# Gate-bias broadcast moved from a DMA to TensorE and ScalarE, router-weight store moved to the sync queue, softmax reciprocals placed in a reused tile

A Trainium2 kernel in raw Bass, reviewed for correctness before it was run.

## The reference

~~~python
import numpy as np
import jax
import jax.numpy as jnp
def _softmax(x, axis=-1):
    return jax.nn.softmax(x, axis=axis)
def _gelu(x):
    return jax.nn.gelu(x, approximate=True)
def _silu(x):
    return jax.nn.silu(x)
def _sigmoid(x):
    return jax.nn.sigmoid(x)
def _layernorm(x, axis=-1, eps=1e-05):
    m = jnp.mean(x, axis=axis, keepdims=True)
    v = jnp.var(x, axis=axis, keepdims=True)
    return (x - m) / jnp.sqrt(v + eps)
def _scatter_add(tgt, idx, src, axis=0):
    return tgt.at[idx].add(src)
def _segment_sum(src, seg, n):
    return jax.ops.segment_sum(src, seg, n)
kernel_name = 'mk_metaformer_d1_conv_nhwc1024_r4_d81d26'
def setup_inputs(seed: int=0):
    np.random.seed(seed)
    _w = jnp.asarray
    def _rec_inputs():
        import jax
        import jax.numpy as jnp
        _gk = jax.random.key(seed)
        x = -0.000125 + 0.9999 * jax.random.normal(jax.random.fold_in(_gk, 1), (1, 64, 32, 256), jnp.float32)
        return x
    x = _rec_inputs()
    def _L0_conv_setup():
        import jax, jax.numpy as jnp
        import numpy as np
        H = 8
        EPS = 1e-05
        def _ln(x, g, b):
            m = jnp.mean(x, axis=-1, keepdims=True)
            v = jnp.mean((x - m) ** 2, axis=-1, keepdims=True)
            return (x - m) * jax.lax.rsqrt(v + EPS) * g + b
        key = jax.random.key(seed)
        B, d_m, n, L, p_d = (1, 64, 32, 256, 32)
        ks = jax.random.split(key, 12)
        s = 0.02
        return {'msa': jax.random.normal(ks[0], (B, d_m, n, L), jnp.float32), 'pairs': jax.random.normal(ks[1], (B, n, n, p_d), jnp.float32), 'ln_m_g': jnp.ones((d_m,), jnp.float32), 'ln_m_b': jnp.zeros((d_m,), jnp.float32), 'ln_p_g': jnp.ones((p_d,), jnp.float32), 'ln_p_b': jnp.zeros((p_d,), jnp.float32), 'Wq': jax.random.normal(ks[2], (d_m, d_m), jnp.float32) * s, 'Wk': jax.random.normal(ks[3], (d_m, d_m), jnp.float32) * s, 'Wv': jax.random.normal(ks[4], (d_m, d_m), jnp.float32) * s, 'Wg': jax.random.normal(ks[5], (d_m, d_m), jnp.float32) * s, 'bg': jnp.zeros((d_m,), jnp.float32), 'Wb': jax.random.normal(ks[6], (p_d, H), jnp.float32) * s, 'Wo': jax.random.normal(ks[7], (d_m, d_m), jnp.float32) * s, 'bo': jnp.zeros((d_m,), jnp.float32)}
    _L0_conv_all = _L0_conv_setup()
    _L0_conv_in = {k: v for k, v in _L0_conv_all.items() if k in ('pairs', 'ln_m_g', 'ln_m_b', 'ln_p_g', 'ln_p_b', 'Wq', 'Wk', 'Wv', 'Wg', 'bg', 'Wb', 'Wo', 'bo')}
    del _L0_conv_all
    def _L0_ffn_setup():
        import jax, jax.numpy as jnp
        import numpy as np
        TOP_K = 2
        key = jax.random.key(seed)
        ks = jax.random.split(key, 8)
        B, S, D, I, E = (4, 512, 256, 512, 8)
        scale = 0.02
        return {'hidden_states': jax.random.normal(ks[0], (B, S, D), dtype=jnp.float32), 'router_w': jax.random.normal(ks[1], (D, E), dtype=jnp.float32) * scale, 'router_b': jnp.zeros((E,), dtype=jnp.float32), 'gate_w': jax.random.normal(ks[2], (E, D, I), dtype=jnp.float32) * scale, 'gate_b': jnp.zeros((E, I), dtype=jnp.float32), 'up_w': jax.random.normal(ks[3], (E, D, I), dtype=jnp.float32) * scale, 'up_b': jnp.zeros((E, I), dtype=jnp.float32), 'down_w': jax.random.normal(ks[4], (E, I, D), dtype=jnp.float32) * scale, 'down_b': jnp.zeros((E, D), dtype=jnp.float32)}
    _L0_ffn_all = _L0_ffn_setup()
    _L0_ffn_in = {k: v for k, v in _L0_ffn_all.items() if k in ('router_w', 'router_b', 'gate_w', 'gate_b', 'up_w', 'up_b', 'down_w', 'down_b')}
    del _L0_ffn_all
    return {'x': x, 'L0_conv_pairs': _L0_conv_in['pairs'], 'L0_conv_ln_m_g': _L0_conv_in['ln_m_g'], 'L0_conv_ln_m_b': _L0_conv_in['ln_m_b'], 'L0_conv_ln_p_g': _L0_conv_in['ln_p_g'], 'L0_conv_ln_p_b': _L0_conv_in['ln_p_b'], 'L0_conv_Wq': _L0_conv_in['Wq'], 'L0_conv_Wk': _L0_conv_in['Wk'], 'L0_conv_Wv': _L0_conv_in['Wv'], 'L0_conv_Wg': _L0_conv_in['Wg'], 'L0_conv_bg': _L0_conv_in['bg'], 'L0_conv_Wb': _L0_conv_in['Wb'], 'L0_conv_Wo': _L0_conv_in['Wo'], 'L0_conv_bo': _L0_conv_in['bo'], 'L0_ffn_router_w': _L0_ffn_in['router_w'], 'L0_ffn_router_b': _L0_ffn_in['router_b'], 'L0_ffn_gate_w': _L0_ffn_in['gate_w'], 'L0_ffn_gate_b': _L0_ffn_in['gate_b'], 'L0_ffn_up_w': _L0_ffn_in['up_w'], 'L0_ffn_up_b': _L0_ffn_in['up_b'], 'L0_ffn_down_w': _L0_ffn_in['down_w'], 'L0_ffn_down_b': _L0_ffn_in['down_b']}
def reference(x, L0_conv_pairs, L0_conv_ln_m_g, L0_conv_ln_m_b, L0_conv_ln_p_g, L0_conv_ln_p_b, L0_conv_Wq, L0_conv_Wk, L0_conv_Wv, L0_conv_Wg, L0_conv_bg, L0_conv_Wb, L0_conv_Wo, L0_conv_bo, L0_ffn_router_w, L0_ffn_router_b, L0_ffn_gate_w, L0_ffn_gate_b, L0_ffn_up_w, L0_ffn_up_b, L0_ffn_down_w, L0_ffn_down_b):
    import jax
    import jax.numpy as jnp
    def _L0_conv_ref(msa, pairs, ln_m_g, ln_m_b, ln_p_g, ln_p_b, Wq, Wk, Wv, Wg, bg, Wb, Wo, bo):
        import jax, jax.numpy as jnp
        import numpy as np
        H = 8
        EPS = 1e-05
        def _ln(x, g, b):
            m = jnp.mean(x, axis=-1, keepdims=True)
            v = jnp.mean((x - m) ** 2, axis=-1, keepdims=True)
            return (x - m) * jax.lax.rsqrt(v + EPS) * g + b
        B, d_m, n, L = msa.shape
        dh = d_m // H
        sqrt_c = jnp.sqrt(jnp.asarray(dh, msa.dtype))
        x = _ln(jnp.transpose(msa, (0, 3, 2, 1)), ln_m_g, ln_m_b)
        p = _ln(pairs, ln_p_g, ln_p_b)
        bias = jnp.transpose(jnp.einsum('bijc,ch->bijh', p, Wb), (0, 3, 1, 2))[:, None]
        def heads(y):
            return jnp.transpose(y.reshape(B, L, n, H, dh), (0, 1, 3, 2, 4))
        q = heads(x @ Wq)
        k = heads(x @ Wk)
        v = heads(x @ Wv)
        g = jax.nn.sigmoid(heads(x @ Wg + bg))
        scores = jnp.einsum('blhnd,blhmd->blhnm', q, k) / sqrt_c + bias
        w = jax.nn.softmax(scores, axis=-1)
        attn = g * jnp.einsum('blhnm,blhmd->blhnd', w, v)
        attn = jnp.transpose(attn, (0, 1, 3, 2, 4)).reshape(B, L, n, d_m)
        out = attn @ Wo + bo
        return jnp.transpose(out, (0, 3, 2, 1))
    def _L0_ffn_ref(hidden_states, router_w, router_b, gate_w, gate_b, up_w, up_b, down_w, down_b):
        import jax, jax.numpy as jnp
        import numpy as np
        TOP_K = 2
        B, S, D = hidden_states.shape
        E = router_w.shape[1]
        x = hidden_states.reshape(-1, D)
        T = x.shape[0]
        logits = x @ router_w + router_b
        probs = jax.nn.softmax(logits, axis=-1)
        top_v, top_i = jax.lax.top_k(probs, TOP_K)
        top_v = top_v / jnp.sum(top_v, axis=-1, keepdims=True)
        weights = jnp.zeros((T, E), dtype=x.dtype).at[jnp.arange(T)[:, None], top_i].set(top_v)
        gate = jnp.einsum('td,edi->eti', x, gate_w) + gate_b[:, None, :]
        up = jnp.einsum('td,edi->eti', x, up_w) + up_b[:, None, :]
        h = jax.nn.silu(gate) * up
        expert_out = jnp.einsum('eti,eid->etd', h, down_w) + down_b[:, None, :]
        y = jnp.einsum('te,etd->td', weights, expert_out)
        return y.reshape(B, S, D)
    def _gn(v, G=32, eps=1e-05):
        B_, H_, W_, C_ = v.shape
        g = v.reshape(B_, H_, W_, G, C_ // G)
        m = jnp.mean(g, axis=(1, 2, 4), keepdims=True)
        s = jnp.var(g, axis=(1, 2, 4), keepdims=True)
        return ((g - m) / jnp.sqrt(s + eps)).reshape(v.shape)
    def _ln_c(v, eps=1e-06):
        m = jnp.mean(v, axis=-1, keepdims=True)
        s = jnp.var(v, axis=-1, keepdims=True)
        return (v - m) / jnp.sqrt(s + eps)
    def _ln_t(v, eps=1e-05):
        m = jnp.mean(v, axis=-1, keepdims=True)
        s = jnp.var(v, axis=-1, keepdims=True)
        return (v - m) / jnp.sqrt(s + eps)
    def _to_tokens(v):
        B_, H_, W_, C_ = v.shape
        return v.reshape(B_, H_ * W_, C_)
    def _from_tokens(t, like):
        return t.reshape(like.shape)
    x = x + _L0_conv_ref(_ln_c(x), L0_conv_pairs, L0_conv_ln_m_g, L0_conv_ln_m_b, L0_conv_ln_p_g, L0_conv_ln_p_b, L0_conv_Wq, L0_conv_Wk, L0_conv_Wv, L0_conv_Wg, L0_conv_bg, L0_conv_Wb, L0_conv_Wo, L0_conv_bo)
    t = _to_tokens(x)
    t = t + _L0_ffn_ref(_ln_t(t), L0_ffn_router_w, L0_ffn_router_b, L0_ffn_gate_w, L0_ffn_gate_b, L0_ffn_up_w, L0_ffn_up_b, L0_ffn_down_w, L0_ffn_down_b)
    x = _from_tokens(t, x)
    return x
_drawn_inputs = setup_inputs
def setup_inputs(seed=0):
    import zlib
    import numpy as np
    out = dict(_drawn_inputs(seed))
    spreads = {'L0_conv_ln_m_g': (1.0, 0.6),
     'L0_conv_ln_m_b': (0.0, 0.8),
     'L0_conv_ln_p_g': (1.0, 0.6),
     'L0_conv_ln_p_b': (0.0, 0.8),
     'L0_conv_bg': (0.0, 0.8),
     'L0_conv_bo': (0.0, 0.1),
     'L0_ffn_router_b': (0.0, 0.1),
     'L0_ffn_gate_b': (0.0, 0.8),
     'L0_ffn_up_b': (0.0, 0.8),
     'L0_ffn_down_b': (0.0, 0.1)}
    factors = {'L0_conv_pairs': 8.0,
     'L0_conv_Wq': 8.0,
     'L0_conv_Wk': 8.0,
     'L0_conv_Wv': 8.0,
     'L0_conv_Wg': 8.0,
     'L0_conv_Wb': 8.0,
     'L0_conv_Wo': 8.0,
     'L0_ffn_gate_w': 3.21,
     'L0_ffn_up_w': 3.181,
     'L0_ffn_down_w': 3.036}
    for name, (base, spread) in spreads.items():
        noise = np.random.default_rng([zlib.crc32(name.encode()), seed]).standard_normal(out[name].shape)
        drawn = base * np.exp(spread * noise) if base else spread * noise
        out[name] = jnp.asarray(drawn.astype(out[name].dtype))
    for name, factor in factors.items():
        out[name] = (out[name] * factor).astype(out[name].dtype)
    return out
~~~

## The kernel before

This version passed the check below.

Parts that the change does not touch are left out, as marked.

~~~python
import concourse.bass as bass
from concourse import mybir
from contextlib import ExitStack
D_MODEL = 64
N_SEQ = 32
L_COL = 256
HEADS = 8
D_HEAD = D_MODEL // HEADS
P_DIM = 32
EXPERTS = 8
FF = 512
P = 128
N_HALF = N_SEQ // 2
QUADS = N_HALF // 4
L_HALF = L_COL // 2
GROUP = 4
CHUNK = 16
PAIR = 2 * CHUNK
PAIRS = L_COL // PAIR
TOK = CHUNK * N_SEQ
VCOL = D_HEAD + 1
Q_SCALE = float(D_HEAD) ** -0.5
TOKENS = D_MODEL * N_SEQ
TILES = TOKENS // P
TOP_K = 2
SLOTS = P
BLOCKS = (TOKENS * TOP_K + EXPERTS * (SLOTS - 1)) // SLOTS
BODY = (BLOCKS - 3) // 4
W_EXP = 2 * 2 * FF + (FF // P) * L_COL
W_PIECE = W_EXP // 3
ASSIGN = TILES * TOP_K
PIECES = 4
PIECE = ASSIGN // PIECES
ROW = L_COL + EXPERTS
EPS_COL = 1e-6
EPS_TOK = 1e-5
def build(nc, x, pairs, ln_m_g, ln_m_b, ln_p_g, ln_p_b, Wq, Wk, Wv, Wg, bg, Wb, Wo, bo,
          router_w, router_b, gate_w, gate_b, up_w, up_b, down_w, down_b, out):
    fp32, fp16, i32 = mybir.dt.float32, mybir.dt.float16, mybir.dt.int32
    ALU, ACT, AX = mybir.AluOpType, mybir.ActivationFunctionType, mybir.AxisListType
    ctx = ExitStack()
    with ctx:
        def sb(name, shape, dt=fp32):
            return ctx.enter_context(nc.sbuf_tensor(name, shape, dt))
        def sem(name):
            return ctx.enter_context(nc.semaphore(name))
        x_rows = sb("x_rows", [P, N_HALF, L_COL])
        z_stack = sb("z_stack", [P, L_COL, N_SEQ], fp16)
        w_exp = sb("w_exp", [P, EXPERTS * 2 * W_EXP], fp16)
        w_stage = sb("w_stage", [P, 3, W_PIECE])
        kq = sb("kq", [P, GROUP * TOK + 2 * TOK])
        z_two = sb("z_two", [P, 2, PAIR * N_SEQ], fp16)
        s_exp = sb("s_exp", [P, 2, 2, TOK])
        e_t = sb("e_t", [P, 2, 2, TOK])
        v_t = sb("v_t", [P, 2, 8 * HEADS * GROUP * VCOL])
        gate = sb("gate", [P, 2, 2 * 4 * D_MODEL])
        g_pre = sb("g_pre", [P, 2 * 4 * D_MODEL])
        att_n = sb("att_n", [P, 4, 2, D_MODEL])
        att_t = sb("att_t", [P, TOK])
        v_flat = v_t[:].rearrange("p a b -> p (a b)")
        proj, att = (kq[:, (GROUP + i) * TOK:(GROUP + i + 1) * TOK] for i in range(2))
        q_hi, q_lo, k_hi, k_lo = (z_two[:, i, TOK * k:TOK * (k + 1)] for i in range(2) for k in range(2))
        ident = sb("ident", [P, P])
        ident_h = sb("ident_h", [P, P], fp16)
        ones_h = sb("ones_h", [P, P], fp16)
        w_hi = sb("w_hi", [P, 4 * D_MODEL], fp16)
        w_lo = sb("w_lo", [P, 4 * D_MODEL], fp16)
        bias_t = sb("bias_t", [64, 2 * P], fp16)
        pick = sb("pick", [64, P], fp16)
        head_mask = sb("head_mask", [P, GROUP])
        kb_head = sb("kb_head", [P, GROUP])
        small = sb("small", [P, 218])
        tok_s = sb("tok_s", [P, 2, 4, 32])
        pair_c = sb("pair_c", [P, 64])
        small_i = sb("small_i", [P, 2], i32)
        maxes = sb("maxes", [P, 2, 2 * CHUNK])
        rden = sb("rden", [P, 2, 32])
        wo_half2 = sb("wo_half2", [P, 2, D_MODEL])
        center = gate[:, 1, 0:P]
        before = k_lo[:, 384:512]
        banks = ctx.enter_context(nc.psum_tensor("bank", [P, 8, 512], fp32))
        bank = [banks[:, i, :] for i in range(8)]
        order = (0, 2, 1, 3)
        stages = [(h, q) for h in range(2) for q in order]
        stacked = [bank[k] for k in range(QUADS)] + [bank[6 + k % 2] for k in range(QUADS)]
        et_flat = e_t[:].rearrange("p a b c -> p (a b c)")
        se_flat = s_exp[:].rearrange("p a b c -> p (a b c)")
        k_exp = kq[:, 0:GROUP * TOK].rearrange("p (h t) -> p h t", h=GROUP)
        q_sb = [kq[:, GROUP * TOK + TOK * i:GROUP * TOK + TOK * (i + 1)] for i in range(2)]
        z_pair = [z_two[:, i, :] for i in range(2)]
        qe_words = kq[:, 0:GROUP * TOK]
        ve_flat = v_flat[:, 8 * TOK:]
# ... lines 93 to 97 left out
        x_col = [[t[:, n, :] for n in range(4)] for t in x_col]
        x_col.append([t[:, L_COL * n:L_COL * (n + 1)] for t in (gate[:, 0, :], att_t) for n in range(2)])
        squares = [se_flat[:, TOK * k:TOK * (k + 1)] for k in range(QUADS)]
        z_tok = [kq[:, TOK * k:TOK * (k + 1)] for k in range(QUADS)]\
            + [et_flat[:, TOK * k:TOK * (k + 1)] for k in range(QUADS)]
        z_parts = [spare[0][:, TOK * k:TOK * (k + 1)] for k in range(6)]\
            + [z_words[:, TOK * k:TOK * (k + 1)] for k in range(2)]
        z_parts = [z.bitcast(fp16).rearrange("p (t s d) -> p t s d", t=8, s=2) for z in z_parts]
        w_raw = par_flat[:, 0:256]
        w_fold = par_flat[:, 256:512]
        pr = [spare[1][:, 256 * i:256 * (i + 1)].rearrange("p (i c) -> p i c", c=P_DIM) for i in range(2)]
        pair_g, pair_b = pair_c[:, 0:1], pair_c[:, 1:2]
        wb_sb = pair_c[:, 2:10]
        pair_mv = pair_c[:, 16:32].rearrange("p (j s) -> p j s", s=2)
        pair_sd, pair_r, pair_t = (pair_c[:, 32 + 8 * i:40 + 8 * i] for i in range(3))
        eps_col, eps_tok = pair_c[:, 12:13], pair_c[:, 13:14]
        bn_pair = g_pre[:, 320:368].rearrange("p (j s) -> p j s", s=6)
        bn = g_pre[:, 0:96].rearrange("p (n s) -> p n s", s=6)
        bn2 = g_pre[:, 128:320].rearrange("p (n s) -> p n s", s=12)
        mv = small[:, 0:32].rearrange("p (n s) -> p n s", s=2)
        neg_mean = g_pre[:, 96:112]
        g_col, b_col, bo_col, bg_col, qb_col, kb_col, vb_col, gb_col = (small[:, 144 + i:145 + i] for i in range(8))
        v_tile = [v_t[:, i, :].rearrange("p (t h b c) -> p t h b c", t=8, h=HEADS, b=GROUP) for i in range(2)]
        N_TABLES = 13
        N_CONST, N_PAR, N_CENTER, N_ONES, N_PREP = 10, 18, 7, 2 + 2 * 4, 1 + 1 + 1 + 1 + 2
        var_col, sd_col, rs_col, tmp_col = (small[:, 32 + 16 * i:48 + 16 * i] for i in range(4))
        sd_tok = small[:, 96:112]
        sum_tok, sd_all, rs_tok, tmp_tok = ([tok_s[:, h, i, :] for h in range(2)] for i in range(4))
        rw_sb = small[:, 192:208].rearrange("p (c e) -> p c e", c=2)
        rb_row = small[:, 208:216]
        spare_row = small[:, 216:217]
        minus_mean = gate[:, 1, P:2 * P]
        wo_half = g_pre[:, 128:192]
        z_flat = z_stack[:].rearrange("p l n -> p (l n)")
        z_stack_v = z_stack[:].rearrange("p (a l) (h n) -> p a l h n", a=2, h=2)
        xn = z_stack[:].rearrange("p l n -> p (l n)").bitcast(fp32).rearrange("p (n l) -> p n l", n=N_HALF)
        gate_b_all = x_rows[:].rearrange("p n l -> p (n l)")
        up_b_all = v_flat[:, 0:EXPERTS * FF]
        down_b_all = et_flat
        x_t = [[half[:, TOK * k:TOK * k + TOK] for k in range(4)] for half in (qe_words, se_flat)]
        ws_flat = w_stage[:].rearrange("p k w -> p (k w)")
        def two(flat, at, size, dt=None, parts=None):
# ... lines 140 to 144 left out
            return out2
        xg = two(ws_flat, 0, ROW)
        x_hi = two(ve_flat, 0, P, fp16, 2)
        x_lo = two(ve_flat, 256, P, fp16, 2)
        y_sum = two(ws_flat, 1024, L_COL)
        yw = two(ws_flat, 1536, L_COL)
        h_sb = two(ws_flat, 2048, FF)
        g_sum = two(se_flat, 0, FF)
        g_silu = two(se_flat, 1024, FF)
        u_sum = [proj, att]
        h_hi = two(qe_words, 0, FF // 2, fp16, 4)
        h_lo = two(qe_words, 512, FF // 2, fp16, 4)
        r_place = se_flat.bitcast(fp16).rearrange("p (c t a) -> p c t a", c=PIECES, a=PIECE)
        r_values = gate[:].rearrange("p a b -> p (a b)")[:, 400:].bitcast(fp16).rearrange("p (t a) -> p t a", a=ASSIGN)
        r_dense, r_share = (ws_flat[:, 2048 + 128 * i:2048 + 128 * (i + 1)].rearrange("p (n e) -> p n e", n=TILES)
                            for i in range(2))
        r_iota128 = att_t[:, 0:128].bitcast(i32)
# ... lines 162 to 200 left out
                count[0] += 1
                eng.wait_ge(signal, count[0])
                return count[0]
            return step
        names = """
            const_p const_v z_in0 z_in1 dve_step x_in0 x_in1 x_in2 x_in3 par_in pairs_in pair_par_in r_in
            w_in0 w_in1 w_in2 w_prep ones_ready pair_v pool_pair root_out table_loaded
            stats_ready mean_ready negm_ready xcol_dve xcol_act cen_ready sq_ready sum_ready pair_stats
            ztok_ready zhi_ready zlo_pool zlo_dve ztr_ready zst_act zst_dve
            pe_prep pe_bias vec_copied bias_high bias_copied
            q_ps k_ps v_ps g_ps s_ps av_ps at_ps wo_ps
            q_ready k_ready max_ready sub_ready exp_ready et_ready v_ready
            rden_ready norm_ready gate_ready gate_one gated_ready x1_ready w_hi_done w_hi_pool w_lo_done
            rw_ready rt_ps rt_sb logit_ps lt_ready lt_ps rs_ready xn_act xn_pool rows_out x1_out
            route_p sel_ready route_ps shift_ready prob_ready den_ready wfirst_ready w_ready
            dense_out values_ready place_ready tab_ps gather_ready tables_ready bias_rows up_rows zero_ready pad_out
            x_got0 x_got1 share_ready xt_ps xh_ready xl_ready gu_ps gadd_ready silu_ready uadd_ready
            h_ready ht_ps hh_ready hl_ready y_ps yadd_ready y_ready y_landed0 y_landed1 landed_ready""".split()
        s = {n: sem(n) for n in names}
        token_rows = nc.dram_tensor("token_rows", (TOKENS, ROW), fp32, kind="Internal").ap()
        r_view = token_rows.rearrange("(d h n) l -> h d n l", h=2, n=N_HALF)
        block = ctx.enter_context(nc.Block())
        x_view = x[0].rearrange("d (h n) l -> h d n l", h=2)
        @block.sync
        def _(sp):
            for q in range(QUADS):
                for h in range(2):
                    sp.dma_start(x_rows[64 * h:64 * h + 64, 4 * q:4 * q + 4, :],
                                 x_view[h, :, 4 * q:4 * q + 4, :]).then_inc(s[f"x_in{q}"], 16)
            for h in range(2):
                rows = slice(64 * h, 64 * h + 64)
                for k, w in enumerate((Wq, Wk, Wv, Wg)):
                    sp.dma_start(w_raw[rows, 64 * k:64 * k + 64], w).then_inc(s["par_in"], 16)
                for col, v in ((g_col, ln_m_g), (b_col, ln_m_b), (bo_col, bo), (bg_col, bg)):
                    sp.dma_start(col[rows, :], v.rearrange("(d a) -> d a", a=1)).then_inc(s["par_in"], 16)
                sp.dma_start(wo_half[rows, :], Wo).then_inc(s["par_in"], 16)
            sp.dma_start(rw_sb, router_w.rearrange("(c p) e -> p c e", p=P)).then_inc(s["r_in"], 16)
            sp.dma_start(rb_row, router_b.partition_broadcast(P)).then_inc(s["r_in"], 16)
            def load_weights(e):
                parts = (gate_w[e].rearrange("(c p) i -> p c i", p=P), up_w[e].rearrange("(c p) i -> p c i", p=P),
                         down_w[e].rearrange("(c p) l -> p c l", p=P))
                for k in range(3):
                    if e >= 1:
                        if k < 2:
                            sp.wait_ge(s["w_hi_done"], 2 * (e - 1) + k + 1)
                        sp.wait_ge(s["w_lo_done"], 3 * (e - 1) + k + 1)
                    c = 2 if k < 2 else 4
                    sp.dma_start(w_stage[:, k, :].rearrange("p (c i) -> p c i", c=c),
                                 parts[k]).then_inc(s[f"w_in{k}"], 16)
            def copy_tokens(j):
                if j == 4:
                    sp.wait_ge(s["zst_dve"], 3)
                    sp.wait_ge(s["zst_act"], QUADS + 1)
                if j >= 4:
# ... lines 255 to 266 left out
            o_view = out[0:TOKENS, :].rearrange("(d h n) l -> h d n l", h=2, n=N_HALF)
            up_rows = up_b.rearrange("e i -> (e i)")
            for part in range(2):
                if part == 1:
                    sp.wait_ge(s["av_ps"], 2 * PAIRS)
                    for k in range(2):
                        half = slice(EXPERTS * FF // 2 * k, EXPERTS * FF // 2 * (k + 1))
                        sp.dma_start(up_b_all[:, half], up_rows[half].partition_broadcast(P)).then_inc(s["up_rows"], 16)
                sp.wait_ge(s["x1_ready"], 1 + PAIRS // 2 * (part + 1))
                cols = slice(L_HALF * part, L_HALF * (part + 1))
                for h in range(2):
                    sp.dma_start(o_view[h, :, :, cols], x_rows[64 * h:64 * h + 64, :, cols])\
                        .then_inc(s["x1_out"], 16)
            sp.wait_ge(s["zero_ready"], 1)
            sp.dma_start(out[TOKENS:TOKENS + SLOTS, :], ws_flat[:, 0:L_COL]).then_inc(s["pad_out"], 16)
            sp.dma_start(down_b_all, down_b.rearrange("e l -> (e l)").partition_broadcast(P)).then_inc(s["bias_rows"], 16)
            for part in range(2):
                if part == 0:
                    sp.wait_ge(s["xn_act"], TILES // 2)
                else:
                    sp.wait_ge(s["xn_act"], TILES - 4)
                    sp.wait_ge(s["xn_pool"], 4)
                tiles = slice(TILES // 2 * part, TILES // 2 * (part + 1))
                for h in range(2):
                    sp.dma_start(r_view[h, :, tiles, 0:L_COL], xn[64 * h:64 * h + 64, tiles, :])\
                        .then_inc(s["rows_out"], 16)
            sp.wait_ge(s["x1_out"], 64)
            sp.wait_ge(s["rt_ps"], 2 * (TILES // 4))
            sp.dma_start(gate_b_all, gate_b.rearrange("e i -> (e i)").partition_broadcast(P)).then_inc(s["bias_rows"], 16)
            sp.wait_ge(s["x1_out"], 64)
            sp.wait_ge(s["pad_out"], 16)
            for i in range(2):
                sp.wait_ge(s[f"y_landed{i}"], 16 * ((BLOCKS + 1 - i) // 2))
        @block.gpsimd
        def _(pool):
            const = steps(pool, s["const_p"])
            def eye(t):
                const(pool.memset(t, 0.0))
                const(pool.affine_select(out=t, in_=t, compare_op=ALU.not_equal, fill=1.0, base=0,
                                         pattern=[[-1, t.shape[1]]], channel_multiplier=1))
            eye(ident[:])
            eye(ident_h[:])
            for h in range(2):
                rows = pick[32 * h:32 * h + 32, :].rearrange("p (u n) -> p u n", u=4)
# ... lines 311 to 314 left out
            const(pool.iota(small_i[:, 0:1], pattern=[[0, 1]], base=0, channel_multiplier=1))
            mean_b = pair_mv[:, :, 0:1].broadcast_to([P, 8, P_DIM])
            rstd_b = pair_r.unsqueeze(2).broadcast_to([P, 8, P_DIM])
            pair = steps(pool, s["pool_pair"])
            pool.wait_ge(s["pair_stats"], 16)
# ... lines 320 to 398 left out
            for n in range(TILES - 4, TILES):
                pool.tensor_scalar(xn[:, n, :], x_rows[:, n, :], mv[:, n, 0:1], rs_col[:, n:n + 1],
                                   ALU.subtract, ALU.mult).then_inc(s["xn_pool"], 1)
            pool.wait_ge(s["prob_ready"], 1)
            pool.tensor_scalar(r_den, r_exp, 1.0, None, ALU.add).then_inc(s["den_ready"], 1)
# ... lines 404 to 412 left out
            pool.wait_ge(s["rows_out"], 64)
            pool.wait_ge(s["dense_out"], 32)
            pool.wait_ge(s["x1_out"], 64)
            pool.wait_ge(s["pad_out"], 16)
            pool.wait_ge(s["gather_ready"], 1)
            def gather(b):
                if b >= 2:
# ... lines 420 to 442 left out
        def _(pe):
            def keep_warm(count, free_bank=bank[7]):
                for _ in range(count):
                    pe.matmul(free_bank[:], ident_h[:], ones_h[:].unsqueeze(1).broadcast_to([P, 4, P]),
# ... lines 447 to 602 left out
            keep_warm(12, bank[3])
            scores(0, 0, first=True)
            pe.wait_ge(s["ztok_ready"], 2 * QUADS)
            values(0, z)
            gates(0, z)
            for k in range(QUADS, 2 * QUADS):
                stack_tokens(k)
            pe_step(0, 0, first=True)
            with pe.Fori(0, PAIRS // 2 - 1) as i:
                pe_step(2 * i + 1, 1)
                pe_step(2 * i + 2, 0)
            def router_tokens(c, k):
                if c == 1:
                    pe.wait_ge(s["rt_sb"], k + 1)
                for t in range(4):
                    mm = pe.transpose(bank[k][:, P * t:P * t + P], x_rows[:, 4 * k + t, P * c:P * c + P], ident[:])
                mm.then_inc(s["rt_ps"], 1)
            def router_logits(c, k):
                pe.wait_ge(s["rt_sb"], 4 * c + k + 1)
                mm = pe.matmul(bank[4][32 * k:32 * k + 32, :], rw_pad[:, c, :], x_t[c][k], start=(c == 0),
                               stop=(c == 1), skip_group_check=True)
                if c == 1 and k == 3:
                    mm.then_inc(s["logit_ps"], 1)
# ... lines 626 to 639 left out
            router_logits(0, 3)
            keep_warm(4, bank[5])
            project_out(PAIRS - 1)
            keep_warm(4, bank[5])
            pe.wait_ge(s["x1_ready"], 1 + PAIRS)
            router_tokens(1, 0)
            router_tokens(1, 1)
            router_logits(1, 0)
            router_tokens(1, 2)
            router_logits(1, 1)
            router_tokens(1, 3)
            router_logits(1, 2)
            router_logits(1, 3)
            pe.wait_ge(s["lt_ready"], 1)
            for k in range(4):
                mm = pe.transpose(bank[6][:, P * k:P * k + P], logit_t[:, P * k:P * k + P], ident[:])
            mm.then_inc(s["lt_ps"], 1)
            pe.wait_ge(s["sel_ready"], 1)
            pe.matmul(bank[3][:, 128:136], ones_h[:], r_incl[:, TILES - 1:EXPERTS * TILES:TILES], start=True, stop=True)
            pe.matmul(bank[3][:, 0:128], before, r_sel, start=True, stop=False, skip_group_check=True)
            pe.matmul(bank[3][:, 0:128], ones_h[:], r_incl, start=False, stop=True, skip_group_check=True)\
                .then_inc(s["route_ps"], 1)
            pe.wait_ge(s["wfirst_ready"], 1)
            keep_warm(8)
            pe.wait_ge(s["values_ready"], 1)
            for a in range(ASSIGN):
                if a % PIECE == 0:
                    pe.wait_ge(s["place_ready"], a // PIECE + 1)
                mm = pe.matmul(bank[4][:, 0:BLOCKS], r_place[:, a // PIECE, :, a % PIECE], r_values[:, :, a], start=(a == 0),
                               stop=(a == ASSIGN - 1))
            mm.then_inc(s["tab_ps"], 1)
            keep_warm(21)
            GU = [[bank[0], bank[1]], [bank[2], bank[3]]]
            XT, HT, YB = bank[4], bank[5], bank[6]
            expert_reg = [pe.alloc_register(f"pe_expert{i}") for i in range(2)]
            def load_expert(b, par):
                pe.reg_load(expert_reg[par], t_expert[0:1, bass.ds(b, 1)])
            def weights_of(par):
                return pe.snap(expert_reg[par], min_val=0, max_val=EXPERTS - 1) * (2 * W_EXP)
            def tokens_in(turn, par, first=False):
                b = 2 * turn + par
                pe.wait_ge(s[f"x_got{par}"], 16 * (turn + 1))
                if not first:
                    pe.wait_ge(s["xl_ready"], b)
                for c in range(2):
                    mm = pe.transpose(XT[:, P * c:P * c + P], xg[par][:, P * c:P * c + P], ident[:])
                mm.then_inc(s["xt_ps"], 1)
            def hidden(b, par, k, e, first=False):
# ... lines 688 to 692 left out
                for xs, w in ((x_hi, 0), (x_hi, 1), (x_lo, 0)):
                    for c in range(2):
                        mm = pe.matmul(GU[par][k][:], xs[par][:, c, :],
                                       w_exp[:, w * W_EXP + k * W_PIECE + c * FF:][:, bass.ds(e, FF)],
                                       start=(n == 0), stop=(n == 5))
                        n += 1
                mm.then_inc(s["gu_ps"], 1)
            def hidden_turned(b, par, first=False):
# ... lines 701 to 703 left out
                for c in range(4):
                    mm = pe.transpose(HT[:, P * c:P * c + P], h_sb[par][:, P * c:P * c + P], ident[:])
                mm.then_inc(s["ht_ps"], 1)
            def down(b, par, e, first=False):
# ... lines 708 to 711 left out
                for hs, w in ((h_hi, 0), (h_hi, 1), (h_lo, 0)):
                    if hs is h_lo:
                        pe.wait_ge(s["hl_ready"], b + 1)
                    for c in range(4):
                        mm = pe.matmul(YB[:, 0:L_COL], hs[par][:, c, :],
                                       w_exp[:, w * W_EXP + 2 * W_PIECE + c * L_COL:][:, bass.ds(e, L_COL)],
                                       start=(n == 0), stop=(n == 11))
                        n += 1
                mm.then_inc(s["y_ps"], 1)
            def pe_block(turn, par, first=False, more=2):
                b = 2 * turn + par
                if more >= 1:
                    e1 = weights_of(1 - par)
                    hidden(b + 1, 1 - par, 0, e1, first=first)
                hidden_turned(b, par, first=first)
                if more >= 1:
                    hidden(b + 1, 1 - par, 1, e1, first=first)
                e0 = weights_of(par)
                if more >= 2:
                    load_expert(b + 2, par)
                    tokens_in(turn + 1, par)
                down(b, par, e0, first=first)
            pe.wait_ge(s["tables_ready"], 1)
            load_expert(0, 0)
            load_expert(1, 1)
            tokens_in(0, 0, first=True)
            keep_warm(4)
            e0 = weights_of(0)
            hidden(0, 0, 0, e0, first=True)
            tokens_in(0, 1)
            hidden(0, 0, 1, e0, first=True)
            pe_block(0, 0, first=True)
            with pe.Fori(0, BODY) as i:
                pe_block(2 * i, 1)
                pe_block(2 * i + 1, 0)
                pe_block(2 * i + 1, 1)
                pe_block(2 * i + 2, 0)
            pe_block(2 * BODY, 1, more=1)
            pe_block(2 * BODY + 1, 0, more=0)
        @block.scalar
        def _(act):
            for i in range(4):
                rows = slice(32 * i, 32 * i + 32)
# ... lines 755 to 777 left out
            def high_parts(k):
                act.wait_ge(s["ztok_ready"], k + 1)
                act.activation(z_parts[k][:, :, 0, :], z_tok[k].rearrange("p (t d) -> p t d", t=8),
                               ACT.Copy).then_inc(s["zhi_ready"], 1)
            def stack_out(k):
                h, q = stages[k]
                act.wait_ge(s["ztr_ready"], k + 1)
                act.activation(z_stack_v[:, h, :, :, 4 * q:4 * q + 4],
                               stacked[k].bitcast(fp16).rearrange("p (i h l) -> p l h i", i=4, h=2),
                               ACT.Copy).then_inc(s["zst_act"], 1)
            def bias_high():
                act.wait_ge(s["pe_bias"], 1)
                bias_v = bias_t[0:32, :].rearrange("p (h i) -> p h i", i=N_SEQ)
                for i in range(4):
                    rows, cols = slice(32 * i, 32 * i + 32), slice(8 * i, 8 * i + 8)
                    act.activation(bias_v[:, :, cols], bank[6][rows, 0:64].rearrange("p (h i) -> p h i", i=8),
                                   ACT.Copy).then_inc(s["bias_high"], 1)
            bias_high()
            for k in range(QUADS):
# ... lines 797 to 804 left out
            def values_out(j):
# ... lines 806 to 810 left out
                for u in range(GROUP):
                    rows = slice(32 * u, 32 * u + 32)
                    act.activation(v_tile[j % 2][rows, :, :, u, 0:D_HEAD],
                                   bank[4][rows, :].rearrange("p (t h c) -> p t h c", t=8, h=HEADS),
                                   ACT.Copy).then_inc(s["v_ready"], 1)
            def gate_tanh(j):
                act.wait_ge(s["g_ps"], j + 1)
# ... lines 818 to 839 left out
            def weights_high(e, k):
                act.wait_ge(s[f"w_in{k}"], 16 * (e + 1))
                act.activation(w_exp[:, bass.ds(e * 2 * W_EXP + k * W_PIECE, W_PIECE)], w_stage[:, k, :],
                               ACT.Copy).then_inc(s["w_hi_done"], 1)
            def act_step(j):
                more = j + 1 < PAIRS
# ... lines 846 to 868 left out
            def tokens_out(c, k):
                act.wait_ge(s["rt_ps"], 4 * c + k + 1)
                act.activation(x_t[c][k], bank[k][:], ACT.Copy).then_inc(s["rt_sb"], 1)
            tokens_out(0, 0)
            tokens_out(0, 1)
            tokens_out(0, 2)
            tokens_out(0, 3)
            def normalised(n):
                act.activation(xn[:, n, :], x_rows[:, n, :], ACT.Identity, bias=neg_mean[:, n:n + 1],
                               scale=rs_col[:, n:n + 1]).then_inc(s["xn_act"], 1)
            act.activation(sd_tok[:, 1:2], eps_tok, ACT.Sqrt).then_inc(s["table_loaded"], 1)
            tokens_out(1, 0)
            tokens_out(1, 1)
            tokens_out(1, 2)
            tokens_out(1, 3)
            act.wait_ge(s["mean_ready"], 2 * TILES)
            act.activation(sd_col, mv[:, :, 1], ACT.Sqrt, bias=eps_tok).then_inc(s["root_out"], 1)
            act.wait_ge(s["logit_ps"], 1)
            act.activation(logit_t, bank[4][:], ACT.Copy).then_inc(s["lt_ready"], 1)
            act.wait_ge(s["rs_ready"], 1)
            for n in range(TILES - 4):
                normalised(n)
            act.wait_ge(s["shift_ready"], 1)
            act.activation(r_exp, r_exp, ACT.Exp).then_inc(s["prob_ready"], 1)
            act.activation(sd_tok[:, 1:2], eps_tok, ACT.Silu).then_inc(s["table_loaded"], 1)
            act.wait_ge(s["w_ready"], 4)
            for h in range(2):
                act.dma_start(r_view[h, :, :, L_COL:ROW], r_dense[64 * h:64 * h + 64, :, :]).then_inc(s["dense_out"], 16)
            act.wait_ge(s["tables_ready"], 1)
            def tokens_high(b, par, first=False):
                act.wait_ge(s["xt_ps"], b + 1)
                if not first:
                    act.wait_ge(s["gu_ps"], 2 * (b - 1))
                act.activation(x_hi[par], bank[4][:, 0:L_COL].rearrange("p (c t) -> p c t", c=2),
                               ACT.Copy).then_inc(s["xh_ready"], 1)
            def share_of(b):
                e = act.value_load(t_expert[0:1, b:b + 1], min_val=0, max_val=EXPERTS - 1)
                act.activation(t_weight[:, b:b + 1], xg[b % 2][:, L_COL:][:, bass.ds(e, 1)], ACT.Copy)\
                    .then_inc(s["share_ready"], 1)
            def silu(b, par, first=False):
                act.wait_ge(s["gadd_ready"], b + 1)
                if not first:
                    act.wait_ge(s["h_ready"], b - 1)
                act.activation(g_silu[par], g_sum[par], ACT.Silu).then_inc(s["silu_ready"], 1)
            def hidden_high(b, par, first=False):
                act.wait_ge(s["ht_ps"], b + 1)
                act.activation(h_hi[par], bank[5][:].rearrange("p (c t) -> p c t", c=4),
                               ACT.Copy).then_inc(s["hh_ready"], 1)
            def weigh(b, par, first=False):
                act.wait_ge(s["yadd_ready"], b + 1)
                act.wait_ge(s["share_ready"], b + 1)
                if b >= 2:
                    act.wait_ge(s[f"y_landed{b % 2}"], 16 * (b // 2))
                act.activation(yw[par], y_sum[par], ACT.Copy, scale=t_weight[:, bass.ds(b, 1)])\
                    .then_inc(s["y_ready"], 1)
            def act_block(b, par, first=False, more=2):
# ... lines 925 to 930 left out
                weigh(b, par, first=first)
            tokens_high(0, 0, first=True)
            share_of(0)
            tokens_high(1, 1, first=True)
            share_of(1)
            silu(0, 0, first=True)
            act_block(0, 0, first=True)
            for b in range(1, BLOCKS - 2):
                act_block(b, b % 2)
# ... lines 940 to 942 left out
        def _(dve):
# ... lines 944 to 1196 left out
            dve.tensor_tensor(values, values, tid_h.unsqueeze(1).unsqueeze(1).broadcast_to(by_token), ALU.mult)\
                .then_inc(s["values_ready"], 1)
            for c in range(PIECES):
                dve.tensor_tensor(r_place[:, c], r_count,
                                  r_p[:, PIECE * c:PIECE * (c + 1)].unsqueeze(1).broadcast_to([P, P, PIECE]),
                                  ALU.is_equal).then_inc(s["place_ready"], 1)
            dve.wait_ge(s["tab_ps"], 1)
            tok = bank[4][:, 0:BLOCKS]
            empty = r_tab[:, 128:128 + BLOCKS]
            dve.tensor_scalar(t_gather, tok, -1.0, 0.0, ALU.add, ALU.max).then_inc(s["gather_ready"], 1)
            step(dve.tensor_scalar(empty, tok, 0.0, spare_row, ALU.is_equal, ALU.mult))
            step(dve.scalar_tensor_tensor(out=t_scatter, in0=empty, scalar=-1.0, in1=tok, op0=ALU.add, op1=ALU.add))
# ... lines 1209 to 1211 left out
            dve.tensor_scalar(t_expert, r_tab[:, 0:BLOCKS], EXPERTS - 1.0, None, ALU.min)\
                .then_inc(s["tables_ready"], 1)
            dve.wait_ge(s["tables_ready"], 1)
            before_e, past = r_tab[:, 40:40 + BLOCKS], r_tab[:, 80:80 + BLOCKS]
            halves, ints = [r_tab[:, 168 + 40 * i:168 + 40 * i + BLOCKS] for i in range(2)], r_ints[:, 128:128 + BLOCKS]
# ... lines 1217 to 1225 left out
            def tokens_low(b, par, first=False):
                dve.wait_ge(s["xh_ready"], b + 1)
                dve.tensor_tensor(x_lo[par], bank[4][:, 0:L_COL].rearrange("p (c t) -> p c t", c=2), x_hi[par],
                                  ALU.subtract).then_inc(s["xl_ready"], 1)
            def expert_of(b):
                return dve.value_load(t_expert[0:1, bass.ds(b, 1)], min_val=0, max_val=EXPERTS - 1)
            def gate_bias(b, par, e, first=False):
                dve.wait_ge(s["gu_ps"], 2 * b + 1)
                if not first:
                    dve.wait_ge(s["silu_ready"], b - 1)
                dve.tensor_tensor(g_sum[par], bank[2 * par][:], gate_b_all[:, bass.ds(e * FF, FF)], ALU.add)\
                    .then_inc(s["gadd_ready"], 1)
            def up_bias(b, par, e, first=False):
                dve.wait_ge(s["gu_ps"], 2 * b + 2)
                dve.tensor_tensor(u_sum[par], bank[2 * par + 1][:], up_b_all[:, bass.ds(e * FF, FF)], ALU.add)\
                    .then_inc(s["uadd_ready"], 1)
            def gated(b, par, first=False):
# ... lines 1243 to 1251 left out
            def down_bias(b, par, e, first=False):
                dve.wait_ge(s["y_ps"], b + 1)
                dve.tensor_tensor(y_sum[par], bank[6][:, 0:L_COL], down_b_all[:, bass.ds(e * L_COL, L_COL)], ALU.add)\
                    .then_inc(s["yadd_ready"], 1)
            def dve_block(b, par, first=False, more=2):
                if more >= 1:
                    e1 = expert_of(b + 1)
                    gate_bias(b + 1, 1 - par, e1, first=first)
                hidden_low(b, par)
                if more >= 1:
                    up_bias(b + 1, 1 - par, e1)
                if more >= 2:
                    tokens_low(b + 2, par)
                if more >= 1:
                    gated(b + 1, 1 - par, first=first)
                down_bias(b, par, expert_of(b), first=first)
            tokens_low(0, 0)
            tokens_low(1, 1)
            e0 = expert_of(0)
            dve.wait_ge(s["bias_rows"], 32)
            gate_bias(0, 0, e0, first=True)
            dve.wait_ge(s["up_rows"], 32)
            up_bias(0, 0, e0)
            gated(0, 0, first=True)
            dve_block(0, 0, first=True)
            with dve.Fori(0, BODY) as i:
                for k in range(4):
                    dve_block(4 * i + k + 1, (k + 1) % 2)
            dve_block(BLOCKS - 2, 1, more=1)
            dve_block(BLOCKS - 1, 0, more=0)
_INS = ['x', 'L0_conv_pairs', 'L0_conv_ln_m_g', 'L0_conv_ln_m_b', 'L0_conv_ln_p_g', 'L0_conv_ln_p_b', 'L0_conv_Wq',
        'L0_conv_Wk', 'L0_conv_Wv', 'L0_conv_Wg', 'L0_conv_bg', 'L0_conv_Wb', 'L0_conv_Wo', 'L0_conv_bo',
        'L0_ffn_router_w', 'L0_ffn_router_b', 'L0_ffn_gate_w', 'L0_ffn_gate_b', 'L0_ffn_up_w', 'L0_ffn_up_b',
        'L0_ffn_down_w', 'L0_ffn_down_b']
def kernel(**inputs):
# ... lines 1287 to 1292 left out
    for name in _INS:
        a = _np.ascontiguousarray(inputs[name])
        arrays[f"in_{name}_dram"] = a
        args.append(nc.dram_tensor(f"in_{name}_dram", a.shape, _mybir.dt.from_np(a.dtype), kind="ExternalInput").ap())
    args.append(nc.dram_tensor("out_dram", (TOKENS + SLOTS, L_COL), _mybir.dt.float32, kind="ExternalOutput").ap())
    build(nc, *args)
    r = _run(nc, [arrays], core_ids=[0])
    return r.results[0]["out_dram"][:TOKENS].reshape(1, D_MODEL, N_SEQ, L_COL)
~~~

## The change

The 128-partition broadcast of `gate_b` by DMA late in the kernel is replaced by an early load of eight compact rows into `gate_rows`. TensorE spreads each row over all partitions with a one-hot column of `ident`, using PSUM banks that are idle during routing, and ScalarE copies the results into `gate_b_all`. The store of `r_dense` moves from the ScalarE queue to the sync queue. To make room for `gate_rows`, `rden` becomes a view of the token-statistics tile `tok_s`, and some filler matmuls give way to useful ones.

~~~diff
--- before.py
+++ after.py
@@ -30,8 +30,9 @@
 W_PIECE = W_EXP // 3
 ASSIGN = TILES * TOP_K
 PIECES = 4
 PIECE = ASSIGN // PIECES
+GATE_BANK = (0, 1, 2, 5, 6, 0, 1, 2)
 ROW = L_COL + EXPERTS
 EPS_COL = 1e-6
 EPS_TOK = 1e-5
 def build(nc, x, pairs, ln_m_g, ln_m_b, ln_p_g, ln_p_b, Wq, Wk, Wv, Wg, bg, Wb, Wo, bo,
@@ -72,10 +73,10 @@
         small = sb("small", [P, 218])
         tok_s = sb("tok_s", [P, 2, 4, 32])
         pair_c = sb("pair_c", [P, 64])
         small_i = sb("small_i", [P, 2], i32)
+        gate_rows = sb("gate_rows", [EXPERTS, FF])
         maxes = sb("maxes", [P, 2, 2 * CHUNK])
-        rden = sb("rden", [P, 2, 32])
         wo_half2 = sb("wo_half2", [P, 2, D_MODEL])
         center = gate[:, 1, 0:P]
         before = k_lo[:, 384:512]
         banks = ctx.enter_context(nc.psum_tensor("bank", [P, 8, 512], fp32))
@@ -115,8 +116,9 @@
         bn = g_pre[:, 0:96].rearrange("p (n s) -> p n s", s=6)
         bn2 = g_pre[:, 128:320].rearrange("p (n s) -> p n s", s=12)
         mv = small[:, 0:32].rearrange("p (n s) -> p n s", s=2)
         neg_mean = g_pre[:, 96:112]
+        rden = tok_s[:, 0, 0:2, :]
         g_col, b_col, bo_col, bg_col, qb_col, kb_col, vb_col, gb_col = (small[:, 144 + i:145 + i] for i in range(8))
         v_tile = [v_t[:, i, :].rearrange("p (t h b c) -> p t h b c", t=8, h=HEADS, b=GROUP) for i in range(2)]
         N_TABLES = 13
         N_CONST, N_PAR, N_CENTER, N_ONES, N_PREP = 10, 18, 7, 2 + 2 * 4, 1 + 1 + 1 + 1 + 2
@@ -212,9 +214,9 @@
             q_ready k_ready max_ready sub_ready exp_ready et_ready v_ready
             rden_ready norm_ready gate_ready gate_one gated_ready x1_ready w_hi_done w_hi_pool w_lo_done
             rw_ready rt_ps rt_sb logit_ps lt_ready lt_ps rs_ready xn_act xn_pool rows_out x1_out
             route_p sel_ready route_ps shift_ready prob_ready den_ready wfirst_ready w_ready
-            dense_out values_ready place_ready tab_ps gather_ready tables_ready bias_rows up_rows zero_ready pad_out
+            dense_out values_ready place_ready tab_ps gather_ready tables_ready rows_in gb_ps gb_ready bias_rows up_rows zero_ready pad_out
             x_got0 x_got1 share_ready xt_ps xh_ready xl_ready gu_ps gadd_ready silu_ready uadd_ready
             h_ready ht_ps hh_ready hl_ready y_ps yadd_ready y_ready y_landed0 y_landed1 landed_ready""".split()
         s = {n: sem(n) for n in names}
         token_rows = nc.dram_tensor("token_rows", (TOKENS, ROW), fp32, kind="Internal").ap()
@@ -235,8 +237,9 @@
                     sp.dma_start(col[rows, :], v.rearrange("(d a) -> d a", a=1)).then_inc(s["par_in"], 16)
                 sp.dma_start(wo_half[rows, :], Wo).then_inc(s["par_in"], 16)
             sp.dma_start(rw_sb, router_w.rearrange("(c p) e -> p c e", p=P)).then_inc(s["r_in"], 16)
             sp.dma_start(rb_row, router_b.partition_broadcast(P)).then_inc(s["r_in"], 16)
+            sp.dma_start(gate_rows[:], gate_b).then_inc(s["rows_in"], 16)
             def load_weights(e):
                 parts = (gate_w[e].rearrange("(c p) i -> p c i", p=P), up_w[e].rearrange("(c p) i -> p c i", p=P),
                          down_w[e].rearrange("(c p) l -> p c l", p=P))
                 for k in range(3):
@@ -289,11 +292,11 @@
                 tiles = slice(TILES // 2 * part, TILES // 2 * (part + 1))
                 for h in range(2):
                     sp.dma_start(r_view[h, :, tiles, 0:L_COL], xn[64 * h:64 * h + 64, tiles, :])\
                         .then_inc(s["rows_out"], 16)
-            sp.wait_ge(s["x1_out"], 64)
-            sp.wait_ge(s["rt_ps"], 2 * (TILES // 4))
-            sp.dma_start(gate_b_all, gate_b.rearrange("e i -> (e i)").partition_broadcast(P)).then_inc(s["bias_rows"], 16)
+            sp.wait_ge(s["w_ready"], 4)
+            for h in range(2):
+                sp.dma_start(r_view[h, :, :, L_COL:ROW], r_dense[64 * h:64 * h + 64, :, :]).then_inc(s["dense_out"], 16)
             sp.wait_ge(s["x1_out"], 64)
             sp.wait_ge(s["pad_out"], 16)
             for i in range(2):
                 sp.wait_ge(s[f"y_landed{i}"], 16 * ((BLOCKS + 1 - i) // 2))
@@ -653,23 +656,33 @@
             pe.wait_ge(s["lt_ready"], 1)
             for k in range(4):
                 mm = pe.transpose(bank[6][:, P * k:P * k + P], logit_t[:, P * k:P * k + P], ident[:])
             mm.then_inc(s["lt_ps"], 1)
+            def gate_bias_rows(experts):
+                for e in experts:
+                    if e >= 5:
+                        pe.wait_ge(s["gb_ready"], e - 4)
+                    pe.matmul(bank[GATE_BANK[e]], ident[0:EXPERTS, e:e + 1].broadcast_to([EXPERTS, P]), gate_rows[:],
+                              start=True, stop=True).then_inc(s["gb_ps"], 1)
+            pe.wait_ge(s["rows_in"], 16)
+            gate_bias_rows(range(3))
             pe.wait_ge(s["sel_ready"], 1)
             pe.matmul(bank[3][:, 128:136], ones_h[:], r_incl[:, TILES - 1:EXPERTS * TILES:TILES], start=True, stop=True)
             pe.matmul(bank[3][:, 0:128], before, r_sel, start=True, stop=False, skip_group_check=True)
             pe.matmul(bank[3][:, 0:128], ones_h[:], r_incl, start=False, stop=True, skip_group_check=True)\
                 .then_inc(s["route_ps"], 1)
+            gate_bias_rows(range(3, 6))
             pe.wait_ge(s["wfirst_ready"], 1)
-            keep_warm(8)
+            keep_warm(6)
             pe.wait_ge(s["values_ready"], 1)
             for a in range(ASSIGN):
                 if a % PIECE == 0:
                     pe.wait_ge(s["place_ready"], a // PIECE + 1)
                 mm = pe.matmul(bank[4][:, 0:BLOCKS], r_place[:, a // PIECE, :, a % PIECE], r_values[:, :, a], start=(a == 0),
                                stop=(a == ASSIGN - 1))
             mm.then_inc(s["tab_ps"], 1)
-            keep_warm(21)
+            gate_bias_rows(range(6, EXPERTS))
+            keep_warm(15)
             GU = [[bank[0], bank[1]], [bank[2], bank[3]]]
             XT, HT, YB = bank[4], bank[5], bank[6]
             expert_reg = [pe.alloc_register(f"pe_expert{i}") for i in range(2)]
             def load_expert(b, par):
@@ -735,8 +748,9 @@
             load_expert(0, 0)
             load_expert(1, 1)
             tokens_in(0, 0, first=True)
             keep_warm(4)
+            pe.wait_ge(s["gb_ready"], EXPERTS)
             e0 = weights_of(0)
             hidden(0, 0, 0, e0, first=True)
             tokens_in(0, 1)
             hidden(0, 0, 1, e0, first=True)
@@ -890,11 +904,14 @@
                 normalised(n)
             act.wait_ge(s["shift_ready"], 1)
             act.activation(r_exp, r_exp, ACT.Exp).then_inc(s["prob_ready"], 1)
             act.activation(sd_tok[:, 1:2], eps_tok, ACT.Silu).then_inc(s["table_loaded"], 1)
-            act.wait_ge(s["w_ready"], 4)
-            for h in range(2):
-                act.dma_start(r_view[h, :, :, L_COL:ROW], r_dense[64 * h:64 * h + 64, :, :]).then_inc(s["dense_out"], 16)
+            act.wait_ge(s["x1_out"], 64)
+            act.wait_ge(s["xn_act"], TILES - 4)
+            act.wait_ge(s["xn_pool"], 4)
+            for e in range(EXPERTS):
+                act.wait_ge(s["gb_ps"], e + 1)
+                act.activation(gate_b_all[:, FF * e:FF * (e + 1)], bank[GATE_BANK[e]], ACT.Copy).then_inc(s["gb_ready"], 1)
             act.wait_ge(s["tables_ready"], 1)
             def tokens_high(b, par, first=False):
                 act.wait_ge(s["xt_ps"], b + 1)
                 if not first:
@@ -1267,9 +1284,10 @@
                 down_bias(b, par, expert_of(b), first=first)
             tokens_low(0, 0)
             tokens_low(1, 1)
             e0 = expert_of(0)
-            dve.wait_ge(s["bias_rows"], 32)
+            dve.wait_ge(s["bias_rows"], 16)
+            dve.wait_ge(s["gb_ready"], EXPERTS)
             gate_bias(0, 0, e0, first=True)
             dve.wait_ge(s["up_rows"], 32)
             up_bias(0, 0, e0)
             gated(0, 0, first=True)
~~~

## The check

The check is the build for the chip, then a run in the instruction-level simulator with its race detector on. The run must end, and the outputs must be finite and agree with the reference within bounds. The ways it can end:

A. it passes
B. a data race: two accesses to the same memory (SBUF, PSUM or DRAM) that nothing orders, a PSUM bank conflict among them
C. a semaphore race: a wait that different increments can meet, or an increment or clear that is not ordered with a wait and can change what the wait sees
D. deadlock or hang: instructions wait on each other for ever, whether the build finds the cycle, the simulator stops, or the run times out
E. NaN or inf turns up in an output or on the way
F. wrong values: finite, but they differ from the reference by more than the check allows
G. a read of memory that was never written or still holds another tile's data, or an access out of bounds
H. the build refuses the kernel: no space, an operand or instruction that the hardware rules do not allow, or a check of the builder such as low-precision accumulation
I. the chip stops the program with an error

## The review, before the run

**PSUM banks.** `GATE_BANK = (0, 1, 2, 5, 6, 0, 1, 2)` avoids bank 3 (routing), bank 4 (table matmuls) and bank 7 (`keep_warm`).
- Rows 0–2 overwrite the router transposes. ScalarE has finished reading those, because `router_logits(1, k)` waited for `rt_sb` up to 8.
- Row 3 takes bank 5. TensorE already used it as filler there and then waited for `x1_ready`.
- Row 4 takes bank 6, the turned logits. It is issued after `pe.wait_ge(s["sel_ready"], 1)`. A selection can only follow the read of the logits, but that VectorE code is not shown.
- Rows 5, 6 and 7 reuse banks 0, 1 and 2 after `gb_ready` ≥ 1, 2 and 3, which are exactly the copies of rows 0, 1 and 2.
- The expert loop needs banks 0–3, 5 and 6. `pe.wait_ge(s["gb_ready"], EXPERTS)` stands before the first `hidden`. Only `tokens_in(0, 0)` on bank 4 runs ahead of it, and that is covered by `tables_ready`.

**Overwriting `x_rows` (`gate_b_all`).** Every known reader is closed before ScalarE's first copy:
- Output DMAs: 2 parts × 2 halves × 16 = 64, matched by the `x1_out` wait.
- TensorE transposes: `tokens_out(1, 3)` waited for `rt_ps` ≥ 8.
- ScalarE's own 12 normalisations: `xn_act` ≥ `TILES - 4`.
- GpSimd's four: `xn_pool` ≥ 4.
- VectorE statistics: `mean_ready` and `rs_ready`.

VectorE, the reader of the new contents, waits for `gb_ready` ≥ 8.

**Deadlock.** TensorE blocks at row 5 until ScalarE copies row 0. ScalarE first needs `shift_ready`, `x1_out` and `xn_pool`. The most `shift_ready` can need from TensorE here is `route_ps`, which is incremented before row 3. `prob_ready`, which feeds `den_ready` and probably `wfirst_ready`, comes before the ScalarE gate loop. ScalarE's wait for `gb_ps` = 7 needs the table matmuls, whose `values_ready` and `place_ready` come from VectorE. Nothing visible makes VectorE wait for the gate copies before then, so there is no cycle.

**Counts.** `bias_rows` loses one DMA, leaving 16, and its visible wait drops from 32 to 16. `dense_out` still gets 2 × 16 = 32 for GpSimd. `rows_in` gets 16. `gb_ps` and `gb_ready` have one incrementing engine each, and nothing clears them.

**Moved store.** SP now waits for `w_ready` ≥ 4 after its `rows_out` stores, and those depend only on the normalisations. ScalarE loses its own `w_ready` wait. Its first reuse of the scratch follows `xt_ps`, which follows the gather, which follows `dense_out`.

**Shapes and numerics.** The stationary operand is 8 × 128 with step 0, the moving operand is 8 × 512 fp32, and the output is one full bank. Both operands start at partition 0. Column `e` of `ident` on rows 0–7 is one-hot, so the product is row `e` everywhere. Each matmul is its own start/stop group. All eight rows of `gate_rows` are written before use, and `FF*e` covers 4096 columns exactly.

**Space.** The visible tensors summed to about 210,832 bytes per partition. Adding 2,048 and removing 256 gives 212,624. The SBUF page of the Trainium skill leaves about 208 KiB (212,992) after the descriptor scratch. It fits narrowly, small padding included.

**Least trust: `rden = tok_s[:, 0, 0:2, :]`.** It covers `sum_tok[0]` and `sd_all[0]`. Those belong to the first half's token normalisation, and their consumers should finish before VectorE forms the first attention reciprocal. ScalarE's square root should be ordered by VectorE's wait for its result. The remaining danger is an omitted view, such as `rw_pad`, that also lives in this part of `tok_s` and is filled during attention. Nothing shown says so. The view has the old shape, so the old indexing still works.

A 76%, B 9%, C 1%, D 3%, E 1%, F 4%, G 1%, H 4%, I 1%.

Forecast: A

## The result

The version passed the check. It also gave the right result on a Trainium2 chip.

## An earlier try

An earlier version of this change failed with a data race:

~~~text
RaceCondition: Single-core race (core 0)
WRITE(x_rows) without proper synchronization with prior op READ(x_rows) which is Activation instruction #175, but this WRITE is only synchronized with Activation instructions through #174.
Prior Instruction I-3924 : ACT Activation wait:S[rs_ready]>=1 out=[dt.float32@z_stack_set:[[4096, 128], [1, 256]]] in=[dt.float32@x_rows_set:[[4096, 128], [1, 256]], dt.float32@g_pre_set+96:[[512, 128], [1, 1]], dt.float32@small_set+64:[[218, 128], [1, 1]], 0] func=ActivationFunctionType.Identity  update:S[xn_act]++1
Current Instruction I-3942 : ACT Activation wait:S[gb_ps]>=1 out=[dt.float32@x_rows_set:[[4096, 128], [1, 512]]] in=[dt.float32@bank_set:[[4096, 128], [1, 512]], 0, 1, 0] func=ActivationFunctionType.Copy  update:S[gb_ready]++1
~~~

From that version to this one:

~~~diff
--- before.py
+++ after.py
@@ -25,19 +25,19 @@
 TOP_K = 2
 SLOTS = P
 BLOCKS = (TOKENS * TOP_K + EXPERTS * (SLOTS - 1)) // SLOTS
 BODY = (BLOCKS - 3) // 4
 W_EXP = 2 * 2 * FF + (FF // P) * L_COL
 W_PIECE = W_EXP // 3
 ASSIGN = TILES * TOP_K
 PIECES = 4
 PIECE = ASSIGN // PIECES
-GATE_BANK = (0, 1, 2, 5, 7, 6, 2, 3)
+GATE_BANK = (0, 1, 2, 5, 6, 0, 1, 2)
 ROW = L_COL + EXPERTS
 EPS_COL = 1e-6
 EPS_TOK = 1e-5
 def build(nc, x, pairs, ln_m_g, ln_m_b, ln_p_g, ln_p_b, Wq, Wk, Wv, Wg, bg, Wb, Wo, bo,
           router_w, router_b, gate_w, gate_b, up_w, up_b, down_w, down_b, out):
     fp32, fp16, i32 = mybir.dt.float32, mybir.dt.float16, mybir.dt.int32
     ALU, ACT, AX = mybir.AluOpType, mybir.ActivationFunctionType, mybir.AxisListType
     ctx = ExitStack()
     with ctx:
@@ -653,20 +653,20 @@
             router_tokens(1, 3)
             router_logits(1, 2)
             router_logits(1, 3)
             pe.wait_ge(s["lt_ready"], 1)
             for k in range(4):
                 mm = pe.transpose(bank[6][:, P * k:P * k + P], logit_t[:, P * k:P * k + P], ident[:])
             mm.then_inc(s["lt_ps"], 1)
             def gate_bias_rows(experts):
                 for e in experts:
-                    if e == 6:
-                        pe.wait_ge(s["gb_ready"], 3)
+                    if e >= 5:
+                        pe.wait_ge(s["gb_ready"], e - 4)
                     pe.matmul(bank[GATE_BANK[e]], ident[0:EXPERTS, e:e + 1].broadcast_to([EXPERTS, P]), gate_rows[:],
                               start=True, stop=True).then_inc(s["gb_ps"], 1)
             pe.wait_ge(s["rows_in"], 16)
             gate_bias_rows(range(3))
             pe.wait_ge(s["sel_ready"], 1)
             pe.matmul(bank[3][:, 128:136], ones_h[:], r_incl[:, TILES - 1:EXPERTS * TILES:TILES], start=True, stop=True)
             pe.matmul(bank[3][:, 0:128], before, r_sel, start=True, stop=False, skip_group_check=True)
             pe.matmul(bank[3][:, 0:128], ones_h[:], r_incl, start=False, stop=True, skip_group_check=True)\
                 .then_inc(s["route_ps"], 1)
@@ -900,18 +900,19 @@
             act.wait_ge(s["logit_ps"], 1)
             act.activation(logit_t, bank[4][:], ACT.Copy).then_inc(s["lt_ready"], 1)
             act.wait_ge(s["rs_ready"], 1)
             for n in range(TILES - 4):
                 normalised(n)
             act.wait_ge(s["shift_ready"], 1)
             act.activation(r_exp, r_exp, ACT.Exp).then_inc(s["prob_ready"], 1)
             act.activation(sd_tok[:, 1:2], eps_tok, ACT.Silu).then_inc(s["table_loaded"], 1)
             act.wait_ge(s["x1_out"], 64)
+            act.wait_ge(s["xn_act"], TILES - 4)
             act.wait_ge(s["xn_pool"], 4)
             for e in range(EXPERTS):
                 act.wait_ge(s["gb_ps"], e + 1)
                 act.activation(gate_b_all[:, FF * e:FF * (e + 1)], bank[GATE_BANK[e]], ACT.Copy).then_inc(s["gb_ready"], 1)
             act.wait_ge(s["tables_ready"], 1)
             def tokens_high(b, par, first=False):
                 act.wait_ge(s["xt_ps"], b + 1)
                 if not first:
                     act.wait_ge(s["gu_ps"], 2 * (b - 1))
~~~

## Which parts matter

Each of these was run through the same check:

- the change without its part at lines 239 to 295 (from `def load_weights(e):`) of the kernel before: deadlocked ("DeadlockException: Deadlock detected! / simulate(): machine quiescent with 57 timeline(s) still parked — deadlock: /   core 0 I-178: parked on SemWait { wait: SyncWait { sync_type: semaphore, id: 216, ant_name: Some("y_landed0"), wait_mode: sem_ge_imm, wait_value: Some(320), wait_reg: None }, receive_overhead_ns: 0 }")
- the change without its part at lines 894 to 1271 (from `act.wait_ge(s["w_ready"], 4)`) of the kernel before: failed with a data race ("RaceCondition: Single-core race (core 0) / WRITE(token_rows) without proper synchronization with prior op WRITE(token_rows) that updates dense_out to 16, but this WRITE only waited on dense_out >= 0. Both are SDMA packets (numbered per (queue, engine) ring, over the whole run, in the order their producers registered them): prior is packets on HWDGE queue of SP (qSPDynamicHW) engines 0,1,2,3,4,5,6,7,8,9,10,11,12,13,14,15 (#71 on engine 0); current is packets on HWDGE queue of Activation (qActDynamicHW) engines 0,1,2,3,4,5,6,7,8,9,10,11,12,13,14,15 (#16 on")

## Why

**Reuse of `x_rows`.** The copies into `gate_b_all` overwrite tiles that ScalarE itself has just read. The earlier try had the waits on `x1_out` and `xn_pool` but not `act.wait_ge(s["xn_act"], TILES - 4)`, and it failed with a data race there.
- The reported read waits on `rs_ready` and uses `g_pre_set+96` and `small_set+64`. These are `neg_mean` and `rs_col` for n = 0, so it is `normalised(0)`.
- The reported write covers columns 0 to 511 and waits for `gb_ps` ≥ 1, so it is the copy for e = 0.
- Both run on ScalarE, in program order, and the checker still wants a semaphore. `TILES - 4` is 12, the number of ScalarE normalisations, so the added wait covers all of them.

The other readers that the review names are met by separate waits, though some of the increments stand in lines left out: 64 on `x1_out`, 4 on `xn_pool`, 8 on `rt_ps` and 32 on `mean_ready`.

**PSUM reuse.** Rows 5, 6 and 7 use banks 0, 1 and 2 after `pe.wait_ge(s["gb_ready"], e - 4)`, that is, after copies 1, 2 and 3. Before the first `hidden`, `pe.wait_ge(s["gb_ready"], EXPERTS)` protects all the reused banks.

The earlier `GATE_BANK` put row 4 in bank 7, the default bank of `keep_warm`. The `keep_warm(6)` that follows rows 3 to 5 would then overwrite it, with no printed wait for ScalarE's copy. It also put row 7 in bank 3, which held the routing counts. That run stopped on `x_rows`, so the effect of either choice is not run.

**Deadlock.** In TensorE's order, rows 0 to 2 come first, then the routing matmuls with `route_ps`, then rows 3 to 5. Row 5 waits for ScalarE's first copy. In ScalarE's order, that copy follows `shift_ready`, `prob_ready` and the `x_rows` waits. No printed wait there needs a TensorE instruction later than row 4. Whether placing row 5 before the routing matmuls would close a cycle depends on lines left out; not run.

**Linked pieces.** Without the sync-queue part, nothing loads `gate_rows` and nothing stores `r_dense`. `rows_in` and `dense_out` then get no increments.
- TensorE waits for `rows_in` ahead of the routing matmuls, and GpSimd waits for `dense_out` ahead of its gathers.
- The printed parked wait matches the first of SP's last two: BLOCKS is 39, and 16 × 20 = 320. It lies downstream, and the run does not say which missing increment stopped the kernel first.

Without the ScalarE and VectorE part, the old store stays on ScalarE's queue beside the new one on SP's. Both write the same columns of `token_rows`, and the run reports that race. With that part gone, nothing increments `gb_ready` and VectorE would still want 32 on `bias_rows`, which now gets 16. That run ended on the race, so neither shortage was reported.

**`rden` and space.** `rden` covers `sum_tok[0]` and `sd_all[0]`. Their uses are left out, so the passing run, with the race detector on, is the evidence that the sharing is ordered.

The printed tensors sum to 212,624 bytes, under about 212,800. With the old `rden` kept they would sum to 212,880.

## On a chip

This version also gave the right result on a Trainium2 chip, which covers the inputs and timing of that execution only. The PSUM page of the Trainium skill says two engines on one bank and quadrant at the same time raise a collision error instead of stalling, so the bank reuse must rest on waits in the code, for rows 5 to 7 and the first `hidden` those on `gb_ready`, and not on luck in timing.

## The review in hindsight

The forecast was right. The deciding step was to list every known reader of `x_rows` and match each to a wait, including "ScalarE's own 12 normalisations: `xn_act` ≥ `TILES - 4`". The earlier try shows that this entry carries the result, because without that wait the checker reports a race. The review gave it one line among five. It named the reads as ScalarE's own, but did not say why program order would not do, and a reader could easily call this wait redundant.

The bank trace was also sound: it noted that the plan avoids banks 3, 4 and 7, and it paired rows 5 to 7 with the copies of rows 0 to 2.

The review left `rden` open with "should finish before". The printed lines do not close that, and only the run did.

## What to carry to other kernels

When an engine overwrites a buffer it has read itself, look for a semaphore wait covering those reads; the race detector did not accept program order on ScalarE. When a transfer moves to another queue, check that the old issue is gone and the new one is present: here a leftover store raced with the new one, and a version with neither store nor row load hung, with a wait far downstream as the one printed. In a hang, count the missing increments back from the parked wait, since the one reported may only be the last in the chain.
